# A change to a kernel

A Trainium2 kernel in raw Bass. Each change is traced through the code before it is run; then its result is given, and at the end why.

## The inputs

From the reference program:

~~~python
kernel_name = 'mk_pixart_resid_d2_seqx_r8_7bfd85'
~~~

The reference program's inputs, by name, type and shape:

~~~text
x: float32 [2, 512, 128]
cond_1024: float32 [2, 128]
ctx_1024: float32 [2, 154, 128]
mask_BxS_bf0: bool [2, 512]
mask_BxS2_bf0: bool [2, 154]
L0_xcond_n1_w: float32 [6, 256, 128]
L0_xcond_n1_b: float32 [6, 256]
L0_xcond_n2_w: float32 [6, 256, 128]
L0_xcond_n2_b: float32 [6, 256]
L0_xcond_n3_w: float32 [6, 256, 128]
L0_xcond_n3_b: float32 [6, 256]
L0_xcond_qkv_w: float32 [6, 384, 128]
L0_xcond_so_w: float32 [6, 128, 128]
L0_xcond_cq_w: float32 [6, 128, 128]
L0_xcond_ck_w: float32 [6, 128, 128]
L0_xcond_cv_w: float32 [6, 128, 128]
L0_xcond_co_w: float32 [6, 128, 128]
L0_xcond_f1_w: float32 [6, 512, 128]
L0_xcond_f1_b: float32 [6, 512]
L0_xcond_f2_w: float32 [6, 128, 512]
L0_xcond_f2_b: float32 [6, 128]
L0_ffn_ln_gamma: float32 [128]
L0_ffn_ln_beta: float32 [128]
L0_ffn_gate_w: float32 [8, 128]
L0_ffn_w1: float32 [8, 256, 128]
L0_ffn_w2: float32 [8, 128, 256]
L1_xcond_W_att: float32 [256, 128]
L1_xcond_V_att: float32 [128, 1]
L1_xcond_Wi: float32 [256, 384]
L1_xcond_Uh: float32 [128, 384]
L1_xcond_b: float32 [384]
L1_ffn_gate_w: float32 [128, 8]
L1_ffn_sh_gate: float32 [128, 256]
L1_ffn_sh_up: float32 [128, 256]
L1_ffn_sh_down: float32 [256, 128]
L1_ffn_rt_gate: float32 [8, 128, 256]
L1_ffn_rt_up: float32 [8, 128, 256]
L1_ffn_rt_down: float32 [8, 256, 128]
~~~

## The kernel

This version passes the check below. Parts that the changes do not touch are left out, as marked.

~~~python
from contextlib import ExitStack
import numpy as np
import concourse.bass as bass
from concourse import mybir
FP32 = mybir.dt.float32
BF16 = mybir.dt.bfloat16
ALU = mybir.AluOpType
ACT = mybir.ActivationFunctionType
AX = mybir.AxisListType
P = 128
B, S, S2, D = 2, 512, 154, 128
NL, H, HD = 6, 16, 8
DFF = 512
NE, FE = 8, 256
EPS = 1e-5
NT = B * S // P
TB = S // P
TAIL = 32
SC = P + TAIL
NEG = -1.0e30
ONES = float(np.array([0x3F803F80], np.uint32).view(np.float32)[0])
SCALE = 1.0 / float(np.sqrt(np.float32(HD)))
# ... lines 23 to 37 stand in the diff
ITEMS = [(0, "k", 0), (1, "q", 0), (1, "k", 0), (2, "q", 1), (2, "k", 1), (3, "q", 0), (4, "q", 1)]
ITEM_L = len(ITEMS)
RD_L, RD_AT = 7, [1, 3, 5, 6, 7]
# ... lines 41 to 47 stand in the diff
    ctx = ExitStack()
    with ctx:
        def sb(name, shape, dt=FP32):
            return ctx.enter_context(nc.sbuf_tensor(name, shape, dt))
        def sem(name):
            return ctx.enter_context(nc.semaphore(name))
        bank = [ctx.enter_context(nc.psum_tensor(f"bank{i}", [P, 512], FP32)) for i in range(8)]
        scratch = nc.dram_tensor("stack_scratch", (2, NSLOT, P, 2, S), BF16, kind="Internal").ap()
        ident = sb("ident", [P, P])
# ... lines 57 to 61 left out
        XN = sb("XN", [P, NT, D])
        XT = sb("XT", [P, B * S])
        condT = sb("condT", [P, B])
        ctxT = sb("ctxT", [P, B, SC])
# ... lines 66 to 69 left out
        stacks = sb("stacks", [P, 2, H * B * S // 2])
# ... lines 71 to 73 left out
        AD = sb("AD", [P, NL, 3, 2, B])
        ADL = sb("ADL", [P, 3, 2, B])
        WA = sb("WA", [P, 12 * D])
# ... lines 77 to 96 stand in the diff
        mask_raw = mask_words.bitcast(mybir.dt.uint8)
        orec = sb("orec", [P, 2, UH, TB])
        att = sb("att", [P, NT, D])
        attT = XT
        HL = share[:, 0:4 * B * S].rearrange("p (n t) -> p n t", t=S)
        H0 = stacks[:, :, :].rearrange("p a n -> p (a n)").rearrange("p (n t) -> p n t", t=S)
        HT = stacks[:, :, :].rearrange("p a n -> p (a n)")[:, 0:(2 * NE + 2) * S].rearrange("p (n t) -> p n t", t=S)
        RT = att[:, :, :].rearrange("p t d -> p (t d)")
        sg = PTT
        gb = sb("gb", [P, 2])
        mg = sb("mg", [P, 2, NE])
# ... lines 108 to 120 stand in the diff
        th = work[:, KB:2 * KB].rearrange("p (b s) -> p b s", b=B)
        ex = work[:, 2 * KB:3 * KB].rearrange("p (b s) -> p b s", b=B)
        EW = work[:, 3 * KB:6 * KB].rearrange("p (b g s) -> p b g s", b=B, g=3)
        prod = work[:, 6 * KB:9 * KB].rearrange("p (g b s) -> p g b s", b=B, g=3)
# ... lines 125 to 145 left out
        small_in = sem("small_in")
        scan_in = sem("scan_in")
        expert_in = sem("expert_in")
        expert2_in = sem("expert2_in")
        wa_in, wf_in = sem("wa_in"), sem("wf_in")
        const_ready, stack_ones = sem("const_ready"), sem("stack_ones")
        mask_ready, mask_dma = sem("mask_ready"), sem("mask_dma")
        ad_ps, ad_ready, adl_ready = sem("ad_ps"), sem("ad_ready"), sem("adl_ready")
        dve_step = sem("dve_step")
        pool_step = sem("pool_step")
        ln_st, ln_rs, ln_xn = sem("ln_st"), sem("ln_rs"), sem("ln_xn")
        tp_ps, xt_ready = sem("tp_ps"), sem("xt_ready")
        qk_ps, rot_done, hi_done, r1_done, mid_done, lo_done = [
            sem(n) for n in ("qk_ps", "rot_done", "hi_done", "r1_done", "mid_done", "lo_done")]
# ... lines 160 to 166 stand in the diff
        out_done, x_done = sem("out_done"), sem("x_done")
        rt_ready, rt_step, rt_exp, lg_ps = [sem(n) for n in ("rt_ready", "rt_step", "rt_exp", "lg_ps")]
        up_ps, up_ready, hid_ready, down_ps, weighed = [sem(n) for n in ("up_ps", "up_ready", "hid_ready", "down_ps", "weighed")]
        ep_ps, ep_ready, gx_ps, gx_ready, gx_zero, gs_ready, ho_ready, ho_ps = [
            sem(n) for n in ("ep_ps", "ep_ready", "gx_ps", "gx_ready", "gx_zero", "gs_ready", "ho_ready", "ho_ps")]
        u_ps, u_ready, h_new, gate_ps, hb_ready = [sem(n) for n in ("u_ps", "u_ready", "h_new", "gate_ps", "hb_ready")]
        th_ready, score_ps, max_ready, ex_ready = [[sem(f"{n}{b}") for b in range(B)]
                                                   for n in ("th_ready", "score_ps", "max_ready", "ex_ready")]
        dot_ready = [sem(f"dot_ready{g}") for g in range(3)]
        erec_ready, r_scaled, r_pre, r_ready, z_scaled, z_pre, z_ready = [
            sem(n) for n in ("erec_ready", "r_scaled", "r_pre", "r_ready", "z_scaled", "z_pre", "z_ready")]
        hh_ready, q_ready, ca_ready, c_pre, c_ready, zt_ready, omz_ready, zh_ready, hz_ready = [
            sem(n) for n in ("hh_ready", "q_ready", "ca_ready", "c_pre", "c_ready", "zt_ready", "omz_ready", "zh_ready", "hz_ready")]
        apart_dve, apart_pe, apart_sp = sem("apart_dve"), sem("apart_pe"), sem("apart_sp")
        block = ctx.enter_context(nc.Block())
        NSMALL = 10
        def wcol(k):
            return WA[:, k * D:(k + 1) * D]
# ... lines 185 to 190 stand in the diff
            nc.gpsimd.memset(GX[:, :, 3, :], 0.0)
            nc.gpsimd.memset(GX[:, S:S + U, 0:3, :], 0.0).then_inc(gx_zero, 1)
            inverse_root(LN0 + 3)
# ... lines 194 to 202 left out
                    g.wait_ge(hb_ready, blk * U + (k + 1) * half_u)
                    nc.gpsimd.tensor_copy(GS[:, k * half_u:(k + 1) * half_u, :, :],
                                          GX[:, bass.ds(blk * U + (U + k * half_u), half_u), :, :]).then_inc(gs_ready, 1)
# ... lines 206 to 211 stand in the diff
                                     bias=gb[:, 1:2]).then_inc(rt_ready, 1)
            act.wait_ge(rt_step, 1)
            nc.scalar.activation(lg[:, 2, :, :], lg[:, 1, :, :], ACT.Exp).then_inc(rt_exp, 1)
# ... lines 215 to 219 left out
            nc.scalar.copy(EP, bank[0][:, 0:B * S2].rearrange("p (b s) -> p b s", b=B)).then_inc(ep_ready, 1)
            for b in range(B):
                nc.scalar.copy(EW[:, b, :, :], bank[1 + 6 * b][:, 0:3 * S2].rearrange("p (g s) -> p g s", g=3)).then_inc(ep_ready, 1)
            for n in range(3 * B):
                b, gate = n // 3, n % 3
                act.wait_ge(gx_ps, n + 1)
                nc.scalar.activation(GX[:, 0:S, gate, b], bank[2 + n % 5][:, :], ACT.Identity,
                                     bias=sbias[:, gate:gate + 1]).then_inc(gx_ready, 1)
# ... lines 228 to 246 left out
            for b in range(B):
                act.wait_ge(tp_ps, TP0 + 4 * B + b + 1)
                nc.scalar.copy(RT[:, b * S:(b + 1) * S], bank[b][:, :]).then_inc(rt_ready, 1)
# ... lines 250 to 254 left out
        def post_vector(v, link, run_norm):
# ... lines 256 to 266 left out
            def weigh(n_experts, comb, done):
                groups = -(-n_experts // 4)
                for j in range(NT):
                    for q in range(groups):
                        v.wait_ge(down_ps, done + j * groups + q + 1)
                        for e in range(4 * q, min(4 * q + 4, n_experts)):
                            src = bank[6 + (j * groups + q) % 2][:, (e % 4) * D:(e % 4 + 1) * D]
# ... lines 274 to 282 left out
            v.wait_ge(ln_xn, XN0 + NT)
# ... lines 284 to 287 left out
            V.tensor_tensor(lg[:, 1, :, :], lg[:, 0, :, :], wide(small[:, 0, :]), ALU.subtract).then_inc(rt_step, 1)
# ... lines 289 to 291 left out
            link(V.tensor_tensor(lg[:, 3, :, :], lg[:, 2, :, :], wide(small[:, 2, :]), ALU.mult))
            first_greatest(lg[:, 3, :, :], small[:, 3, :], lg[:, 4, :, :], small[:, 4, :], lg[:, 5, :, :])
            link(V.scalar_tensor_tensor(out=lg[:, 6, :, :], in0=lg[:, 5, :, :], scalar=-2.0, in1=lg[:, 3, :, :],
                                        op0=ALU.mult, op1=ALU.add))
            first_greatest(lg[:, 6, :, :], small[:, 5, :], lg[:, 7, :, :], small[:, 6, :], lg[:, 8, :, :])
            link(V.tensor_tensor(lg[:, 5, :, :], lg[:, 5, :, :], lg[:, 8, :, :], ALU.add))
# ... lines 298 to 304 stand in the diff
            weigh(NE, lg[:, 9, :, :], 0)
            run_norm(XI, XN, LN0 + 3)
            scan_vector(v)
            for b in range(B):
                v.wait_ge(ho_ps, b + 1)
                x = XI[:, TB * b:TB * (b + 1), :]
                link(V.tensor_tensor(x, x, bank[b][:, :].rearrange("p (t d) -> p t d", t=TB), ALU.add))
# ... lines 312 to 318 left out
            for j in range(NT):
                V.tensor_scalar(Y[:, j, :], XN[:, j, :], small[:, 3, j:j + 1], None, ALU.mult).then_inc(ln_xn, 1)
            for b in range(B):
                for n in range(b * N1, (b + 1) * N1):
                    v.wait_ge(up_ready, B * N0 + n + 1)
                    if n == N1:
                        v.wait_ge(down_ps, 2 * NT + 3 * TB)
                    V.tensor_tensor(HT[:, n % N1, :], sg[:, n % 2, :], bank[3 + 2 * (n % 2)][:, :], ALU.mult).then_inc(hid_ready, 1)
                for j in range(TB * b, TB * (b + 1)):
                    for q in range(3):
                        v.wait_ge(down_ps, 2 * NT + j * 3 + q + 1)
                        for e in range(4 * q, min(4 * q + 4, NE + 1)):
                            src = bank[6 + (j * 3 + q) % 2][:, (e % 4) * D:(e % 4 + 1) * D]
# ... lines 332 to 339 left out
        def scan_vector(v):
# ... lines 341 to 343 left out
            with v.Fori(0, S // U) as blk:
                for k in range(U):
                    n = blk * U + (k + 1)
                    before = HR[:, (k - 1) % U, :]
                    def dot(gate, b, scale):
                        V.scalar_tensor_tensor(out=prod[:, gate, b, :], in0=ex[:, b, :], scalar=scale, in1=EW[:, b, gate, :],
                                               op0=ALU.mult, op1=ALU.mult, accum_out=gr[:, gate, b:b + 1]).then_inc(dot_ready[gate], 1)
# ... lines 351 to 353 left out
                    V.tensor_scalar(hhalf[:, :], before, 0.5, None, ALU.mult).then_inc(hh_ready, 1)
                    for b in range(B):
                        v.wait_ge(score_ps[b], n)
                        V.tensor_reduce(nm[:, b:b + 1], bank[b][:, 0:S2], AX.X, ALU.max, negate=True).then_inc(max_ready[b], 1)
# ... lines 358 to 363 left out
                    TT(hb[:, :, :], bank[2][:, 0:4 * B].rearrange("p (g b) -> p g b", b=B), GS[:, k, :, :], ALU.add).then_inc(hb_ready, 1)
# ... lines 365 to 401 left out
        def post_tensor(pe, turn):
            mm = nc.tensor.matmul
# ... lines 404 to 457 left out
            with pe.Fori(0, S // U) as blk:
                for k in range(U):
# ... lines 460 to 462 left out
                    mm(bank[3][:, 0:B], watt[:, 0, :], h, start=True, stop=True).then_inc(u_ps, 1)
                    mm(bank[2][:, 0:B], uh[:, 0:D], h, start=True, stop=True)
                    for b in range(B):
                        pe.wait_ge(th_ready[b], n)
                        mm(bank[b][:, 0:S2], vrep[:, :], th[:, b, :], start=True, stop=True).then_inc(score_ps[b], 1)
# ... lines 468 to 482 left out
            for b in range(B):
                for n in range(b * N1, (b + 1) * N1):
# ... lines 485 to 487 left out
                    cols = slice((c % 2) * P, (c % 2 + 1) * P)
                    src = (RT if c < 2 * NE else XT)[:, b * S:(b + 1) * S]
                    mm(bank[2 + 2 * (n % 2)][:, :], EWA[:, c // 2, cols], src, start=True, stop=True)
                    mm(bank[3 + 2 * (n % 2)][:, :], EWB[:, c // 2, cols], src, start=True, stop=True).then_inc(up_ps, 1)
# ... lines 492 to 494 left out
        def _(sp):
            for dst, src in ((XI[:, :, :], x_d.rearrange("b (t p) d -> p (b t) d", p=P)),
                             (ident[:, :], ident_d), (condT[:, :], cond_d), (rot[:, :, :], rot_d),
                             (ctxT[:, :, 0:S2], ctx_d.rearrange("b d s -> d b s")),
                             (rev[:, :, :], rev_d), (NW[:, :, :], nw_d), (NB[:, :, :], nb_d),
                             (mask_words[0:1, 0:B * S // 4], mask_d),
                             (mask_words[0:1, B * S // 4:(B * S + B * S2) // 4], mask2_d)):
                sp.dma_start(dst, src).then_inc(small_in, 16)
# ... lines 503 to 515 stand in the diff
                sp.sem_inc(apart_sp, 1)
                k0 = 0 if kinds[0][0] == "q" else 1
                for s in range(NSLOT):
                    if len(kinds) == 2:
                        src = parts[:, j, :, :, :].rearrange("p k c t -> p (k c) t")
                        step = 3 + K_PART[s] - Q_PART[s]
                        src = src[:, Q_PART[s]:Q_PART[s] + step + 1:step, 0:n]
                        dst = scratch[j, s, :, :, 0:n]
                    else:
                        src = parts[:, j, k0, (Q_PART, K_PART)[k0][s], 0:n]
                        dst = scratch[j, s, :, k0, 0:n]
                    sp.dma_start(dst, src).then_inc(stack_wr, 16)
                sp.wait_ge(stack_wr, (l * PARTS_L + i + 1) * NSLOT * 16)
                sp.sem_inc(apart_sp, 1)
                for kind, dst in kinds:
                    sp.dma_start(dst, scratch[j, :, :, 0 if kind == "q" else 1, 0:n].rearrange(
                        "s (d h) t -> (s d) h t", h=H)).then_inc(stack_rd, 16)
                sp.wait_ge(stack_rd, (l * RD_L + RD_AT[i]) * 16)
                sp.sem_inc(apart_sp, 1)
            def maxima(l, u):
                b, h0 = (u % NU) // (H // UH), UH * (u % (H // UH))
                sp.wait_ge(m_ready, (l * UNIT_L + u + 1) * 2)
                sp.sem_inc(apart_sp, 1)
# ... lines 539 to 541 left out
                sp.wait_ge(m_dma, (l * UNIT_L + u + 1) * 32)
                sp.sem_inc(apart_sp, 1)
            with sp.Fori(0, NL) as l:
                sp.wait_ge(ln_st, l * LN_L + 1)
                sp.sem_inc(apart_sp, 1)
                sp.dma_start(WA[:, :], wa_d[bass.ds(l, 1), :, :].rearrange("a p n -> p (a n)")).then_inc(wa_in, 16)
                sp.wait_ge(layer_done, l + 1)
# ... lines 549 to 565 stand in the diff
                sp.dma_start(dst, src).then_inc(expert_in, 16)
            for b in range(B):
                sp.wait_ge(x_done, b + 1)
                sp.dma_start(out_d[b].rearrange("(t p) d -> p t d", p=P), XI[:, TB * b:TB * (b + 1), :]).then_inc(out_done, 16)
# ... lines 570 to 586 stand in the diff
                nc.gpsimd.tensor_tensor(rstd[:, :], vpe[:, :], half[:, :], ALU.pow).then_inc(ln_rs, 1)
            inverse_root(1)
            g.wait_ge(ad_ready, 2)
# ... lines 590 to 597 left out
        def _(act):
# ... lines 599 to 605 left out
            with act.Fori(0, NL) as l:
                def item_cols(m):
                    i, kind, b = ITEMS[m]
                    return i % 2, 0 if kind == "q" else 1, B * SC if i == 0 else S
                def high(m):
                    j, k, n = item_cols(m)
                    act.wait_ge(rot_done, l * ITEM_L + m + 1)
                    if ITEMS[m][0] >= 2:
                        act.wait_ge(stack_wr, (l * PARTS_L + ITEMS[m][0] - 1) * NSLOT * 16)
                    nc.scalar.copy(parts[:, j, k, 0, 0:n], rF[:, m % 3, 0:n]).then_inc(hi_done, 1)
                def middle(m):
                    j, k, n = item_cols(m)
                    act.wait_ge(r1_done, l * ITEM_L + m + 1)
                    nc.scalar.copy(parts[:, j, k, 1, 0:n], rA[:, m % 3, 0:n]).then_inc(mid_done, 1)
# ... lines 620 to 631 left out
                nc.scalar.copy(VC[:, :, :, 0:HD], bank[6][:, 0:B * D].rearrange("p (b h d) -> p b h d", b=B, h=H)).then_inc(v_ready, 1)
# ... lines 633 to 639 left out
                def self_values(b):
                    act.wait_ge(v_ps, l * V_L + 3 + b)
                    nc.scalar.copy(VP[:, TB * b:TB * (b + 1), :, 0:HD],
                                   bank[6 + b][:, :].rearrange("p (t h d) -> p t h d", t=TB, h=H)).then_inc(v_ready, 1)
                rotations([0, 1, 2, 3, 4], {3: lambda: self_values(0)})
                self_values(1)
# ... lines 646 to 682 stand in the diff
                norm(1)
                rotations([5, 6])
                attention(1)
# ... lines 686 to 692 left out
        def _(v):
# ... lines 694 to 699 left out
            def layer_norm(src, dst):
# ... lines 701 to 707 left out
                V.tensor_scalar(vpe[:, :], mv[:, :, 1], EPS, None, ALU.add).then_inc(ln_st, 1)
                yield
                for j in range(NT):
                    V.tensor_scalar(dst[:, j, :], src[:, j, :], mv[:, j, 0:1], rstd[:, j:j + 1],
                                    ALU.subtract, ALU.mult).then_inc(ln_xn, 1)
                yield
            def run_norm(src, dst, n):
                steps = layer_norm(src, dst)
# ... lines 716 to 722 stand in the diff
            V.tensor_scalar(mask_row[0:1, 0:B * S], mask_raw[0:1, 0:B * S], NEG, None, ALU.mult).then_inc(mask_ready, 1)
            for b in range(B):
                V.tensor_scalar(mask_row[0:1, B * S + b * SC:B * S + b * SC + S2],
                                mask_raw[0:1, B * S + b * S2:B * S + (b + 1) * S2], NEG, None, ALU.mult).then_inc(mask_ready, 1)
# ... lines 727 to 731 left out
            V.tensor_scalar(ad[:, :, 0, :], ad[:, :, 0, :], 1.0, None, ALU.add).then_inc(ad_ready, 2)
            v.wait_ge(ln_xn, NT)
            v.sem_inc(layer_done, 1)
            before = chain["n"]
            with v.Fori(0, NL) as l:
                chain["base"] = l * DVE_L + before
                chain["n"] = 0
                def item_cols(m):
                    i, kind, b = ITEMS[m]
                    return i % 2, 0 if kind == "q" else 1, B * SC if i == 0 else S
                def rotate(m):
# ... lines 743 to 756 left out
                    V.tensor_tensor(rF[:, r, 0:n], rA[:, r, 0:n], rB[:, r, 0:n], ALU.add).then_inc(rot_done, 1)
                def residue(m):
# ... lines 759 to 761 left out
                    V.tensor_tensor(rA[:, m % 3, 0:n], rF[:, m % 3, 0:n], parts[:, j, k, 0, 0:n], ALU.subtract).then_inc(r1_done, 1)
# ... lines 763 to 773 left out
                            residue(ms[k - 1])
                        if k >= 2:
                            low(ms[k - 2])
# ... lines 777 to 791 stand in the diff
                                        orec[:, u % 2, :, :].unsqueeze(3).to_broadcast([P, UH, TB, HD]),
                                        ALU.mult).then_inc(att_ready, 1)
                    def maxima(u):
                        ku = kind * NU + u
# ... lines 796 to 806 stand in the diff
                            u, hl = slot // UH, slot % UH
                            if hl == 0 and kind * NU + u >= 2:
                                v.wait_ge(m_ps, l * UNIT_L + kind * NU + u - 1)
                            if kind == 0:
                                for qt in range(TB):
                                    n = TB * slot + qt
                                    v.wait_ge(s1_ps, l * S1_L + n + 1)
                                    V.tensor_reduce(nmax[:, u % 2, hl * TB + qt:hl * TB + qt + 1], bank[2 + n % 2][:, :],
                                                    AX.X, ALU.max, negate=True).then_inc(s1_max, 1)
                            else:
                                for qp in range(2):
                                    n = B * H * TB + 2 * slot + qp
                                    v.wait_ge(s1_ps, l * S1_L + n + 1)
# ... lines 820 to 828 stand in the diff
                run_norm(Y, XN, l * LN_L + 2)
                rotations([0, 1, 2, 3, 4])
                attention(0)
                run_norm(Y, XN, l * LN_L + 3)
# ... lines 833 to 846 left out
        def _(pe):
            mm = nc.tensor.matmul
# ... lines 849 to 854 left out
            pe.wait_ge(const_ready, 2)
            pe.wait_ge(ad_ready, 2)
            def turn(src, xn_before, dst=bank, after=None):
                for b in range(B):
                    for t in range(TB):
                        j = TB * b + t
# ... lines 861 to 867 stand in the diff
                    c = 2 + 2 * (m % 2)
                    if m >= 2:
                        pe.wait_ge(rot_done, l * ITEM_L + m - 1)
                    n = B * SC if i == 0 else S
                    mm(bank[c][:, 0:n], wcol(pair[0]), src, start=True, stop=True)
                    mm(bank[c + 1][:, 0:n], wcol(pair[1]), src, start=True, stop=True).then_inc(qk_ps, 1)
                def attention(kind):
                    k_stack = KS if kind == 0 else KC
                    def first(j, i):
                        b, h = j // H, j % H
                        if kind == 0:
# ... lines 879 to 881 left out
                            mm(bank[2 + n % 2][:, :], QS[0:ROWS1, b, h, i * P:(i + 1) * P],
                               KS[0:ROWS1, b, h, :], start=True, stop=True).then_inc(s1_ps, 1)
                        else:
# ... lines 885 to 887 left out
                            ins = mm(bank[2 + n % 2][:, 256 * (i % 2):256 * (i % 2) + S2],
                                     QS[0:ROWS1, b, h, i * P:(i + 1) * P],
                                     KC[0:ROWS1, h, b * SC:b * SC + S2], start=True, stop=True)
                            if i % 2:
# ... lines 892 to 905 stand in the diff
                            if j % UH == 0:
                                pe.wait_ge(s2_exp, l * S2_L + n - 1)
# ... lines 908 to 979 stand in the diff
                project(0, (CK, CKR), ctxT[:, :, :].rearrange("p b s -> p (b s)"))
                for b in range(B):
                    ins = mm(bank[6][:, b * D:(b + 1) * D], ctxT[:, b, 0:P], wcol(CV), start=True, stop=True)
# ... lines 983 to 1037 left out
    return rot.reshape(P, 2, S), np.eye(P, dtype=np.float32), np.ascontiguousarray(rev)
def layout(a):
# ... lines 1040 to 1055 left out
    rot, ident, rev = tables()
# ... lines 1057 to 1085 left out
~~~

## The check

Each version is built for the chip and then run in the instruction-level simulator with its race detector on. The run must end, and the outputs must be finite and agree with the reference within bounds. A version can fail by a data race, a semaphore race, a deadlock, NaN or inf, wrong values, a read of memory that it has not written, or a refusal by the build. The simulator fills memory that was never written with NaN and refuses most reads of bytes that still belong to an earlier tile. The race detector takes semaphore waits and drains, with what follows from them, as order. Queue order serves between TensorE's matmuls and transposes, except in the row-tile case below; on another engine it does not order a compute instruction's write after an earlier compute instruction's read, whatever the distance. It also counts as data races, when nothing orders them, two engines on one PSUM bank and 32-partition quadrant, reads included; two matmuls from different row tiles of one tiling mode into one bank and quadrant; and two Pool instructions in which different Q7 cores both read or both write the same 16 partitions, the cores being counted from each operand's start partition. A wait on an engine's compute instruction covers its earlier compute instructions. Most reads of SBUF or PSUM bytes last written under another tensor's name are refused, padding included.

## Change 1, to the kernel above

~~~diff
--- before.py
+++ after.py
@@ -23,15 +23,18 @@
 Q_PART = [0, 1, 2, 0, 1, 0]
 K_PART = [0, 0, 0, 1, 1, 2]
 NSLOT = len(Q_PART)
-MASK_ROW = NSLOT * HD
-MAX_ROW = MASK_ROW + 1
-ROWS1 = MASK_ROW + 1
-ROWS2 = MAX_ROW + 2
+PROD = NSLOT * HD
+MASK_ROW = 64
+MAX_ROW = 96
+ROWS1 = MAX_ROW
 WQ, WQR, WK, WKR, WV, WO, CQ, CQR, CK, CKR, CV, CO = range(12)
-LEAD = 6
+LEAD = [6, 8]
 UH = 4
 NU = B * H // UH
 NPT = 3
+PT_AT = [0, 2, 5, 9]
+PT_TILES = 14
+HC = 32
 U = 32
 LN_L, XN_L, TP_L = 3, 3 * NT, 3 * B
 PARTS_L = 5
@@ -41,7 +44,8 @@
 S1_L = B * H * TB + B * H * 2
 S2_L = B * H * TB + B * H + NU
 V_L, VR_L, UNIT_L = 4, 7, 2 * NU
-PV_L = B * H + NU
+STEPS = B * H + TB - 1
+PV_L = STEPS + NU
 DVE_L = 35
 def build(nc, x_d, cond_d, ctx_d, mask_d, mask2_d, rot_d, ident_d, rev_d, nw_d, nb_d, wa_d, wf_d, f1b_d, f2b_d,
           gb_d, mg_d, w1_d, w2_d, watt_d, vatt_d, wi_d, uh_d, sb_d, rgate_d, eg_d, eu_d, ed_d, out_d):
@@ -77,20 +81,21 @@
         WF = sb("WF", [P, 2 * DFF])
         F1B = sb("F1B", [P, 4])
         F2B = sb("F2B", [P, D])
-        QS = stacks[0:ROWS2, 0, :].bitcast(BF16).rearrange("p (b h t) -> p b h t", b=B, h=H)
-        KS = stacks[0:ROWS2, 1, :].bitcast(BF16).rearrange("p (b h t) -> p b h t", b=B, h=H)
+        QS = stacks[0:P, 0, :].bitcast(BF16).rearrange("p (b h t) -> p b h t", b=B, h=H)
+        KS = stacks[0:P, 1, :].bitcast(BF16).rearrange("p (b h t) -> p b h t", b=B, h=H)
         cstack = sb("cstack", [P, H * B * SC // 2])
-        KC = cstack[0:ROWS2, :].bitcast(BF16).rearrange("p (h t) -> p h t", h=H)
+        KC = cstack[0:P, :].bitcast(BF16).rearrange("p (h t) -> p h t", h=H)
         parts = sb("parts", [P, 2, 2, 3, S], BF16)
         work = sb("work", [P, 9 * S])
         rA, rB, rF = [work[:, 3 * S * i:3 * S * (i + 1)].rearrange("p (r t) -> p r t", r=3) for i in range(3)]
         VP = sb("VP", [P, NT, H, HD + 1])
         VC = sb("VC", [P, B, H, HD + 1])
-        VT = sb("VT", [P, B, H // UH, UH, HD + 1])
+        VT = sb("VT", [P, B, H // UH, UH, HC])
         nmax = sb("nmax", [P, 2, UH * TB])
         mrow = sb("mrow", [UH * TB, 2, 2, P], BF16)
-        ring = sb("ring", [P, NPT * TB * S])
-        PT = ring[:, :].rearrange("p (n k q) -> p n k q", n=NPT, k=TB)
+        ring = sb("ring", [P, PT_TILES * S])
+        PT = ring[:, :].rearrange("p (n q) -> p n q", q=S)
+        OT = XN[:, :, :].rearrange("p (u t) d -> p u (t d)", u=2)
         PTT = sb("PTT", [P, 2, S])
         mask_row = PTT[0:1, :, :].rearrange("p a n -> p (a n)").bitcast(BF16)[:, 0:B * S + B * SC]
         mask_words = XN[0:1, :, :].rearrange("p a n -> p (a n)").bitcast(mybir.dt.int32)[:, 0:(B * S + B * S2) // 4]
@@ -108,13 +113,14 @@
         EWA = ring[:, 0:(NE + 1) * FE].rearrange("p (e f) -> p e f", f=FE)
         EWB = ring[:, (NE + 1) * FE:2 * (NE + 1) * FE].rearrange("p (e f) -> p e f", f=FE)
         EWD = cstack[:, 0:2 * (NE + 1) * D].rearrange("p (n d) -> p n d", d=D)
-        lg = sb("lg", [P, 10, NT, NE])
+        lg = work[:, 9 * B * S2:9 * B * S2 + 10 * NT * NE].rearrange("p (n t e) -> p n t e", n=10, t=NT)
         small = sb("small", [P, 8, NT])
-        watt = sb("watt", [P, 2, D])
+        late = parts[:, :, :, :, :].rearrange("p j k c t -> p (j k c t)").bitcast(FP32)
+        watt = late[:, 0:2 * D].rearrange("p (k d) -> p k d", k=2)
         vatt = sb("vatt", [P, 1])
         vrep = sb("vrep", [P, P])
-        wi = sb("wi", [P, 2, 3 * D])
-        uh = sb("uh", [P, 3 * D])
+        wi = late[:, 2 * D:8 * D].rearrange("p (k d) -> p k d", k=2)
+        uh = late[:, 8 * D:11 * D]
         sbias = sb("sbias", [P, 3])
         KB = B * S2
         EP = work[:, 0:KB].rearrange("p (b s) -> p b s", b=B)
@@ -160,7 +166,8 @@
         stack_wr, stack_rd = sem("stack_wr"), sem("stack_rd")
         v_ps, v_ready = sem("v_ps"), sem("v_ready")
         s1_ps, s1_max, m_ps, m_ready, m_dma = [sem(n) for n in ("s1_ps", "s1_max", "m_ps", "m_ready", "m_dma")]
-        s2_ps, s2_exp, pv_done, att_ready = [sem(n) for n in ("s2_ps", "s2_exp", "pv_done", "att_ready")]
+        s2_ps, s2_exp, pv_done, ot_ready, ot_ps, att_ready = [
+            sem(n) for n in ("s2_ps", "s2_exp", "pv_done", "ot_ready", "ot_ps", "att_ready")]
         at_ps, at_ready, pr_ps, x_ready = [sem(n) for n in ("at_ps", "at_ready", "pr_ps", "x_ready")]
         f1_ps, h_ready, f2_ps = [sem(n) for n in ("f1_ps", "h_ready", "f2_ps")]
         layer_done = sem("layer_done")
@@ -185,6 +192,12 @@
         LN0, XN0, TP0 = 1 + NL * LN_L, NT * (1 + NL * LN_L), NL * TP_L
         N0 = 2 * NE
         N1 = 2 * (NE + 1)
+        ATTENDED = B * H + 2
+        def slots(kind):
+            return B * H + LEAD[kind] + (6 if kind == 0 else 3)
+        def evacuated(kind, slot):
+            u4 = slot - LEAD[kind] - (UH + TB if kind == 0 else UH + 1)
+            return u4 // UH if u4 >= 0 and u4 % UH == 0 and u4 // UH < NU else None
         def post_gpsimd(g, inverse_root):
             inverse_root(LN0 + 1)
             inverse_root(LN0 + 2)
@@ -206,6 +219,7 @@
             inverse_root(LN0 + 4)
         def post_scalar(act, turned):
             turned(TP0)
+            act.wait_ge(scan_in, 16 * 7)
             for b in range(B):
                 act.wait_ge(tp_ps, TP0 + B + b + 1)
                 nc.scalar.activation(RT[:, b * S:(b + 1) * S], bank[b][:, :], ACT.Identity, scale=gb[:, 0:1],
@@ -298,7 +312,7 @@
             link(V.tensor_tensor(lg[:, 9, :, :], lg[:, 5, :, :], lg[:, 3, :, :], ALU.mult))
             v.wait_ge(scan_in, 16 * 7)
             V.tensor_copy(vrep[:, :], vatt[:, 0:1].to_broadcast([P, P]))
-            V.tensor_scalar(uh[:, :], uh[:, :], 0.5, None, ALU.mult)
+            V.tensor_scalar(uh, uh, 0.5, None, ALU.mult)
             V.tensor_scalar(wi[:, :, 0:2 * D], wi[:, :, 0:2 * D], 0.5, None, ALU.mult)
             V.tensor_scalar(sbias[:, 0:2], sbias[:, 0:2], 0.5, None, ALU.mult)
             V.tensor_copy(HR[:, U - 1, :], condT[:, :]).then_inc(h_new, 1)
@@ -503,13 +517,11 @@
             sp.wait_ge(mask_ready, 3)
             sp.wait_ge(const_ready, 1)
             sp.wait_ge(stack_ones, 1)
-            for h in range(H):
-                for b in range(B):
-                    sp.dma_start(KS[MASK_ROW:MASK_ROW + 1, b, h, :], mask_row[0:1, b * S:(b + 1) * S]).then_inc(mask_dma, 16)
-                sp.dma_start(KC[MASK_ROW:MASK_ROW + 1, h, :], mask_row[0:1, B * S:]).then_inc(mask_dma, 16)
-            for dst, src in ((gb[:, :], gb_d), (mg[:, :, :], mg_d), (watt[:, :, :], watt_d), (vatt[:, :], vatt_d),
-                             (wi[:, :, :], wi_d), (uh[:, :], uh_d), (sbias[:, :], sb_d)):
-                sp.dma_start(dst, src).then_inc(scan_in, 16)
+            for b in range(B):
+                sp.dma_start(KS[MASK_ROW:MASK_ROW + 1, b, :, :],
+                             mask_row[0:1, b * S:(b + 1) * S].unsqueeze(1).to_broadcast([1, H, S])).then_inc(mask_dma, 16)
+            sp.dma_start(KC[MASK_ROW:MASK_ROW + 1, :, :],
+                         mask_row[0:1, B * S:].unsqueeze(1).to_broadcast([1, H, B * SC])).then_inc(mask_dma, 16)
             def stack(l, i, n, kinds):
                 j = i % 2
                 sp.wait_ge(lo_done, l * ITEM_L + RD_AT[i])
@@ -549,17 +561,20 @@
                 sp.sem_inc(apart_sp, 1)
                 for dst, src in ((WF, wf_d), (F1B, f1b_d), (F2B, f2b_d)):
                     sp.dma_start(dst[:, :], src[bass.ds(l, 1), :, :].rearrange("a p n -> p (a n)")).then_inc(wf_in, 16)
-                stack(l, 0, B * SC, [("k", KC[0:MASK_ROW, :, :])])
+                stack(l, 0, B * SC, [("k", KC[0:PROD, :, :])])
                 for b in range(B):
-                    stack(l, 1 + b, S, [("q", QS[0:MASK_ROW, b, :, :]), ("k", KS[0:MASK_ROW, b, :, :])])
+                    stack(l, 1 + b, S, [("q", QS[0:PROD, b, :, :]), ("k", KS[0:PROD, b, :, :])])
                 for u in range(NU):
                     maxima(l, u)
                 for b in range(B):
-                    stack(l, 3 + b, S, [("q", QS[0:MASK_ROW, b, :, :])])
+                    stack(l, 3 + b, S, [("q", QS[0:PROD, b, :, :])])
                 for u in range(NU, 2 * NU):
                     maxima(l, u)
             sp.wait_ge(layer_done, NL + 1)
             sp.dma_start(EWA[:, 0:NE, :], w1_d).then_inc(expert_in, 16)
+            for dst, src in ((gb[:, :], gb_d), (mg[:, :, :], mg_d), (watt[:, :, :], watt_d), (vatt[:, :], vatt_d),
+                             (wi[:, :, :], wi_d), (uh, uh_d), (sbias[:, :], sb_d)):
+                sp.dma_start(dst, src).then_inc(scan_in, 16)
             sp.dma_start(EWD[:, 0:2 * NE, :], w2_d).then_inc(expert_in, 16)
             sp.wait_ge(down_ps, 2 * NT)
             for dst, src in ((EWA, eg_d), (EWB, eu_d), (EWD, ed_d)):
@@ -570,17 +585,22 @@
             sp.wait_ge(out_done, 16 * B)
         @block.gpsimd
         def _(g):
-            nc.gpsimd.memset(cstack[0:ROWS2, :], ONES)
-            nc.gpsimd.memset(stacks[0:ROWS2, 0, :], ONES).then_inc(const_ready, 1)
+            done = {"n": 0}
+            def settled(ins):
+                done["n"] += 1
+                ins.then_inc(pool_step, 1)
+                g.wait_ge(pool_step, done["n"])
+            settled(nc.gpsimd.memset(stacks[MASK_ROW:MAX_ROW, 0, :], ONES))
+            settled(nc.gpsimd.memset(stacks[MAX_ROW:P, 0, :], 0.0))
+            settled(nc.gpsimd.memset(cstack[MAX_ROW:P, :], ONES))
+            settled(nc.gpsimd.memset(cstack[0:MAX_ROW, :], 0.0))
             nc.gpsimd.memset(half[:, :], -0.5)
             nc.gpsimd.memset(VP[:, :, :, :], 1.0)
             nc.gpsimd.memset(VC[:, :, :, :], 1.0)
-            nc.gpsimd.memset(VT[:, :, :, :, :], 0.0).then_inc(pool_step, 1)
-            g.wait_ge(pool_step, 1)
+            settled(nc.gpsimd.memset(VT[:, :, :, :, :], 0.0))
             for r in range(UH):
-                nc.gpsimd.memset(VT[TAIL * r:TAIL * (r + 1), :, :, r, HD:HD + 1], 1.0).then_inc(pool_step, 1)
-                g.wait_ge(pool_step, r + 2)
-            nc.gpsimd.memset(ctxT[:, :, S2:SC], 0.0).then_inc(const_ready, 1)
+                settled(nc.gpsimd.memset(VT[TAIL * r:TAIL * (r + 1), :, :, r, HD:HD + 1], 1.0))
+            nc.gpsimd.memset(ctxT[:, :, S2:SC], 0.0).then_inc(const_ready, 2)
             g.wait_ge(const_ready, 2)
             def inverse_root(n):
                 g.wait_ge(ln_st, n)
@@ -646,37 +666,43 @@
                 def attention(kind):
                     def attended(b):
                         act.wait_ge(at_ps, l * 2 * B + kind * B + b + 1)
-                        nc.scalar.copy(attT[:, b * S:(b + 1) * S], bank[b][:, :]).then_inc(at_ready, 1)
-                    for slot in range(B * H + LEAD + 3):
-                        j = slot - LEAD
-                        if slot == 26:
+                        nc.scalar.copy(attT[:, b * S:(b + 1) * S], bank[1 - b][:, :]).then_inc(at_ready, 1)
+                    for slot in range(slots(kind)):
+                        j = slot - LEAD[kind]
+                        u = evacuated(kind, slot)
+                        if u is not None:
+                            ku = kind * NU + u
+                            act.wait_ge(pv_done, l * PV_L + (UH * u + UH + TB - 1 if kind == 0 else STEPS + u + 1))
+                            if ku >= 2:
+                                act.wait_ge(ot_ps, l * UNIT_L + ku - 1)
+                            nc.scalar.copy(OT[:, u % 2, :], bank[6 + u % 2][:, :]).then_inc(ot_ready, 1)
+                        if slot == ATTENDED + 1:
                             attended(0)
                         if not 0 <= j < B * H:
                             continue
-                        head = kind * B * H + j
                         u = j // UH
                         if kind == 0:
                             for kc in range(TB):
                                 act.wait_ge(s2_ps, l * S2_L + TB * j + kc + 1)
-                                if kc == 0 and head >= NPT:
-                                    act.wait_ge(pv_done, l * PV_L + head - NPT + 1)
-                                nc.scalar.activation(PT[:, j % NPT, kc, :], bank[4 + kc % 2][:, :], ACT.Exp,
+                                if kc == 0 and j >= 2:
+                                    act.wait_ge(pv_done, l * PV_L + j - 1)
+                                nc.scalar.activation(PT[:, PT_AT[kc] + j % (kc + 2), :], bank[4 + kc % 2][:, :], ACT.Exp,
                                                      scale=SCALE).then_inc(s2_exp, 1)
                         else:
                             base = B * H * TB + (UH + 1) * u
                             if j % UH == 0:
                                 act.wait_ge(s2_ps, l * S2_L + base + 1)
                                 if u >= 2:
-                                    act.wait_ge(pv_done, l * PV_L + B * H + u - 1)
+                                    act.wait_ge(pv_done, l * PV_L + STEPS + u - 1)
                                 nc.scalar.activation(PTT[:, u % 2, :], bank[4 + base % 2][:, :], ACT.Exp,
                                                      scale=SCALE).then_inc(s2_exp, 1)
                             n = base + 1 + j % UH
                             act.wait_ge(s2_ps, l * S2_L + n + 1)
                             if u >= NPT:
-                                act.wait_ge(pv_done, l * PV_L + B * H + u - NPT + 1)
+                                act.wait_ge(pv_done, l * PV_L + STEPS + u - NPT + 1)
                             else:
-                                act.wait_ge(pv_done, l * PV_L + B * H)
-                            nc.scalar.activation(PT[:, u % NPT, j % UH, :], bank[4 + n % 2][:, :], ACT.Exp,
+                                act.wait_ge(pv_done, l * PV_L + STEPS)
+                            nc.scalar.activation(PT[:, u % NPT * UH + j % UH, :], bank[4 + n % 2][:, :], ACT.Exp,
                                                  scale=SCALE).then_inc(s2_exp, 1)
                     attended(1)
                 attention(0)
@@ -716,7 +742,9 @@
                 next(steps)
                 v.wait_ge(ln_rs, n)
                 next(steps)
-            V.memset(stacks[0:ROWS2, 1, :], ONES).then_inc(stack_ones, 1)
+            V.memset(stacks[32:MASK_ROW, 0, :], 0.0)
+            V.memset(stacks[0:MAX_ROW, 1, :], 0.0)
+            V.memset(stacks[MAX_ROW:P, 1, :], ONES).then_inc(stack_ones, 1)
             v.wait_ge(small_in, 16 * NSMALL)
             v.wait_ge(const_ready, 2)
             link(V.memset(mask_row[:, :], NEG))
@@ -777,15 +805,13 @@
                 def update(kind, b):
                     v.wait_ge(pr_ps, l * 2 * B + kind * B + b + 1)
                     y = Y[:, TB * b:TB * (b + 1), :]
-                    ins = V.tensor_tensor(y, y, bank[b][:, :].rearrange("p (t d) -> p t d", t=TB), ALU.add)
-                    return ins
+                    return V.tensor_tensor(y, y, bank[1 - b][:, :].rearrange("p (t d) -> p t d", t=TB), ALU.add)
                 def attention(kind):
                     def normalise(u):
                         ku = kind * NU + u
                         b, h0 = u // (H // UH), UH * (u % (H // UH))
-                        v.wait_ge(pv_done, l * PV_L + (UH * (u + 1) if kind == 0 else B * H + u + 1))
-                        o = bank[6 + u % 2][:, 0:UH * TB * (HD + 1)].rearrange(
-                            "p (h t c) -> p h t c", h=UH, t=TB)
+                        v.wait_ge(ot_ps, l * UNIT_L + ku + 1)
+                        o = bank[0][:, :].rearrange("p (t h c) -> p h t c", h=UH, t=TB)
                         link(V.reciprocal(orec[:, u % 2, :, :], o[:, :, :, HD]))
                         V.tensor_tensor(att[:, TB * b:TB * (b + 1), h0 * HD:(h0 + UH) * HD].rearrange("p t (h d) -> p h t d", h=UH),
                                         o[:, :, :, 0:HD],
@@ -796,11 +822,11 @@
                         v.wait_ge(m_ps, l * UNIT_L + ku + 1)
                         if ku >= 2:
                             v.wait_ge(m_dma, (l * UNIT_L + ku - 1) * 32)
-                        m = bank[6 + u % 2][0:UH * TB, 256:256 + P]
+                        m = bank[1][0:UH * TB, 0:P]
                         V.tensor_copy(mrow[:, u % 2, 0, :], m).then_inc(m_ready, 1)
                         v.wait_ge(m_ready, (l * UNIT_L + ku) * 2 + 1)
                         V.tensor_tensor(mrow[:, u % 2, 1, :], m, mrow[:, u % 2, 0, :], ALU.subtract).then_inc(m_ready, 1)
-                    for slot in range(B * H + LEAD + 3):
+                    for slot in range(slots(kind)):
                         if slot >= 5 and slot % UH == 5 % UH and (slot - 5) // UH < NU:
                             maxima((slot - 5) // UH)
                         if slot < B * H:
@@ -820,9 +846,10 @@
                                     V.tensor_reduce(nmax[:, u % 2, hl * TB + 2 * qp:hl * TB + 2 * qp + 2],
                                                     bank[2 + n % 2][:, :].rearrange("p (t k) -> p t k", t=2)[:, :, 0:S2],
                                                     AX.X, ALU.max, negate=True).then_inc(s1_max, 1)
-                        if slot >= 11 and slot % UH == 11 % UH:
-                            normalise((slot - 11) // UH)
-                        if slot == 28:
+                        u = evacuated(kind, slot - 1)
+                        if u is not None:
+                            normalise(u)
+                        if slot == ATTENDED + 2:
                             update(kind, 0).then_inc(x_ready, 1)
                     link(update(kind, 1))
                     v.wait_ge(x_ready, l * 2 + kind + 1)
@@ -861,7 +888,7 @@
                         pe.wait_ge(ln_xn, xn_before + j + 1)
                         ins = nc.tensor.transpose(bank[b][:, t * P:(t + 1) * P], src[:, j, :], ident[:, :])
                     ins.then_inc(tp_ps, 1)
-            pe.wait_ge(mask_dma, 48 * H)
+            pe.wait_ge(mask_dma, 48)
             with pe.Fori(0, NL) as l:
                 def project(m, pair, src):
                     i, kind, b = ITEMS[m]
@@ -892,14 +919,14 @@
                                 ins.then_inc(s1_ps, 1)
                     def second(j, i):
                         b, h, u = j // H, j % H, j // UH
-                        q = QS[0:ROWS2, b, h, :]
+                        q = QS[0:P, b, h, :]
                         if j % UH == 0 and i == 0:
                             pe.wait_ge(m_dma, (l * UNIT_L + kind * NU + u + 1) * 32)
                         if kind == 0:
                             n = TB * j + i
                             if n >= 2:
                                 pe.wait_ge(s2_exp, l * S2_L + n - 1)
-                            mm(bank[4 + n % 2][:, :], KS[0:ROWS2, b, h, i * P:(i + 1) * P], q,
+                            mm(bank[4 + n % 2][:, :], KS[0:P, b, h, i * P:(i + 1) * P], q,
                                start=True, stop=True).then_inc(s2_ps, 1)
                         elif i == 0:
                             n = B * H * TB + (UH + 1) * u
@@ -908,72 +935,85 @@
                                 pe.sem_inc(apart_pe, 1)
                                 for hl in range(UH):
                                     ins = mm(bank[4 + n % 2][TAIL * hl:TAIL * (hl + 1), :],
-                                             KC[0:ROWS2, h + hl, b * SC + P:(b + 1) * SC],
-                                             QS[0:ROWS2, b, h + hl, :], start=True, stop=True)
+                                             KC[0:P, h + hl, b * SC + P:(b + 1) * SC],
+                                             QS[0:P, b, h + hl, :], start=True, stop=True)
                                 ins.then_inc(s2_ps, 1)
                             n += 1 + j % UH
                             pe.wait_ge(s2_exp, l * S2_L + n - 1)
-                            mm(bank[4 + n % 2][:, :], KC[0:ROWS2, h, b * SC:b * SC + P], q,
+                            mm(bank[4 + n % 2][:, :], KC[0:P, h, b * SC:b * SC + P], q,
                                start=True, stop=True).then_inc(s2_ps, 1)
-                    def values(j, qt):
-                        b, h, u, hl = j // H, j % H, j // UH, j % UH
+                    def bank_free(u):
+                        if kind * NU + u >= 2:
+                            pe.wait_ge(ot_ready, l * UNIT_L + kind * NU + u - 1)
+                    def values_self(step):
+                        pairs = [(step - kc, kc) for kc in range(TB) if 0 <= step - kc < B * H]
+                        if step % UH == 0 and step < B * H:
+                            bank_free(step // UH)
+                        pe.wait_ge(s2_exp, l * S2_L + max(TB * j + kc for j, kc in pairs) + 1)
+                        for j, kc in pairs:
+                            hl = j % UH
+                            ins = mm(bank[6 + j // UH % 2][HC * hl:HC * hl + HD + 1, :], VP[:, TB * (j // H) + kc, j % H, :],
+                                     PT[:, PT_AT[kc] + j % (kc + 2), :], start=(kc == 0), stop=(kc == TB - 1))
+                        ins.then_inc(pv_done, 1)
+                    def values_cross(u):
+                        b, g = u // (H // UH), u % (H // UH)
+                        bank_free(u)
+                        pe.wait_ge(s2_exp, l * S2_L + B * H * TB + (UH + 1) * (u + 1))
+                        mm(bank[6 + u % 2][:, :], VT[:, b, g, :, :].rearrange("p r c -> p (r c)"), PTT[:, u % 2, :],
+                           start=True, stop=False)
+                        for r in range(UH):
+                            ins = mm(bank[6 + u % 2][HC * r:HC * r + HD + 1, :], VC[:, b, UH * g + r, :],
+                                     PT[:, u % NPT * UH + r, :], start=False, stop=True)
+                        ins.then_inc(pv_done, 1)
+                    def turn_values(u):
                         ku = kind * NU + u
-                        cols = slice(qt * P, (qt + 1) * P)
-                        o = bank[6 + u % 2][:, 0:UH * TB * (HD + 1)].rearrange("p (h t c) -> p h t c", h=UH, t=TB)
-                        if kind == 0:
-                            if qt == 0:
-                                if hl == 0:
-                                    pe.wait_ge(m_ready, (l * UNIT_L + ku + 1) * 2)
-                                pe.wait_ge(s2_exp, l * S2_L + TB * (j + 1))
-                            for kc in range(TB):
-                                ins = mm(o[:, hl, qt, :], PT[:, j % NPT, kc, cols], VP[:, TB * b + kc, h, :],
-                                         start=(kc == 0), stop=(kc == TB - 1))
-                            if qt == TB - 1:
-                                ins.then_inc(pv_done, 1)
-                        elif hl == UH - 1:
-                            if qt == 0:
-                                pe.wait_ge(m_ready, (l * UNIT_L + ku + 1) * 2)
-                                pe.wait_ge(s2_exp, l * S2_L + B * H * TB + (UH + 1) * (u + 1))
-                            mm(o[:, :, qt, :], PTT[:, u % 2, cols], VT[:, b, u % (H // UH), :, :], start=True, stop=False)
-                            for r in range(UH):
-                                ins = mm(o[:, r, qt, :], PT[:, u % NPT, r, cols], VC[:, b, h - hl + r, :],
-                                         start=False, stop=(r == UH - 1))
-                            if qt == TB - 1:
-                                ins.then_inc(pv_done, 1)
+                        pe.wait_ge(ot_ready, l * UNIT_L + ku + 1)
+                        if ku >= 1:
+                            pe.wait_ge(att_ready, l * UNIT_L + ku)
+                        for t in range(TB):
+                            ins = nc.tensor.transpose(bank[0][:, t * P:(t + 1) * P], OT[:, u % 2, t * P:(t + 1) * P], ident[:, :])
+                        ins.then_inc(ot_ps, 1)
                     def attended(b):
                         pe.wait_ge(att_ready, l * UNIT_L + kind * NU + (b + 1) * (H // UH))
+                        if b == 0:
+                            pe.wait_ge(m_ready, (l * UNIT_L + (kind + 1) * NU) * 2)
                         for t in range(TB):
-                            ins = nc.tensor.transpose(bank[b][:, t * P:(t + 1) * P], att[:, TB * b + t, :], ident[:, :])
+                            ins = nc.tensor.transpose(bank[1 - b][:, t * P:(t + 1) * P], att[:, TB * b + t, :], ident[:, :])
                         ins.then_inc(at_ps, 1)
                     def output(b):
                         pe.wait_ge(at_ready, l * 2 * B + kind * B + b + 1)
                         for t in range(TB):
-                            ins = mm(bank[b][:, t * P:(t + 1) * P], attT[:, b * S + t * P:b * S + (t + 1) * P],
+                            ins = mm(bank[1 - b][:, t * P:(t + 1) * P], attT[:, b * S + t * P:b * S + (t + 1) * P],
                                      wcol(WO if kind == 0 else CO), start=True, stop=True)
                         ins.then_inc(pr_ps, 1)
-                    for slot in range(B * H + LEAD + 3):
-                        if slot == 25:
+                    for slot in range(slots(kind)):
+                        if slot == ATTENDED:
                             attended(0)
-                        if slot == 27:
+                        if slot == ATTENDED + 1:
                             output(0)
+                        j = slot - LEAD[kind]
                         for i in range(TB):
                             if slot < B * H:
                                 if i == 0 and slot % H == 0:
                                     at = RD_AT[(1 if kind == 0 else 3) + slot // H]
                                     pe.wait_ge(stack_rd, (l * RD_L + at) * 16)
                                 first(slot, i)
-                            if 0 <= slot - LEAD < B * H:
-                                second(slot - LEAD, i)
-                            if 0 <= slot - LEAD - 1 < B * H:
-                                values(slot - LEAD - 1, i)
+                            if 0 <= j < B * H:
+                                second(j, i)
+                        if kind == 0 and 1 <= j <= STEPS:
+                            values_self(j - 1)
+                        if kind == 1 and j >= UH and j % UH == 0 and j // UH <= NU:
+                            values_cross(j // UH - 1)
                         if slot >= UH and slot % UH == 0 and slot // UH <= NU:
                             u = slot // UH - 1
                             ku = kind * NU + u
                             pe.wait_ge(s1_max, l * S1_L + (TB * UH * (u + 1) if kind == 0 else B * H * TB + 2 * UH * (u + 1)))
-                            if ku >= 2:
-                                pe.wait_ge(att_ready, l * UNIT_L + ku - 1)
-                            nc.tensor.transpose(bank[6 + u % 2][0:UH * TB, 256:256 + P], nmax[:, u % 2, :],
-                                                ident[:, :]).then_inc(m_ps, 1)
+                            if ku >= 1:
+                                pe.wait_ge(m_ready, (l * UNIT_L + ku) * 2)
+                            nc.tensor.transpose(bank[1][0:UH * TB, 0:P], nmax[:, u % 2, :], ident[:, :]).then_inc(m_ps, 1)
+                        u = evacuated(kind, slot)
+                        if u is not None:
+                            turn_values(u)
                     attended(1)
                     output(1)
                 pe.wait_ge(wa_in, (l + 1) * 16)
~~~

### Trace

1. The hunks in order.
 - Constants: PROD=48, MASK_ROW=64, MAX_ROW=96, ROWS1=96, LEAD=[6,8], PT_AT/PT_TILES, HC=32, STEPS=35, PV_L=43.
 - Buffers: QS/KS/KC take 128 rows, VT is padded to 32, ring becomes 14 tiles, OT aliases XN.
 - Post buffers: lg moves into work; watt, wi and uh move into parts.
 - New semaphores ot_ready and ot_ps; helpers slots and evacuated; a scan_in wait in post_scalar; uh loses its slice.
 - SP: three broadcast mask DMAs; the scan_in loads move after layer_done NL+1; stack targets become 0:PROD.
 - Pool and DVE: new memsets, Pool's through settled.
 - ACT: copies banks 6/7 to OT; new PT indices; attended on bank 1-b.
 - DVE: normalise reads bank 0, maxima reads bank 1.
 - PE: mask wait 48, values_self, values_cross, turn_values, reordered slots.

2. Space. Ring grows 1024 words (4096 B) and VT 2·4·4·23 = 736 words (2944 B). Removed: lg 2560 B, watt 1024, wi 3072, uh 1536. The net is negative, so no space refusal.

3. Stack rows: is every row of the 128-row contraction written and neutral?
 - Q: 0..47 by DMA; 32..63 zeroed by DVE first, so 48..63 are zero; 64..95 ones; 96..127 zero, then the maxima.
 - K: 0..95 zero, row 64 the mask, 96..127 ones. KC matches.
 - Products: 48..63 give 0, 64 gives the mask, 65..95 give 1·0, 96 and up give maxima·1 and 0·1.
 Q rows 0..31 have no memset, but `QS[0:PROD, b, :, :]` fills them before `stack_rd` lets PE read. `first` takes 96 rows, clear of the maxima. The maxima destination lines are left out.

4. Pool memsets at starts 64, 96, 96, 0: each is `settled`, which waits on pool_step 1..4. half, VP and VC start at 0 like the one before. VT is step 5 and the four VT slices 6..9, each waited. ctxT gives const_ready 2, which satisfies SP's wait for 1 and the others' for 2, and follows all of it. The DVE memsets precede stack_ones on the same engine, and that wait covers them.

5. Mask DMA: source [1,16,512] with step 0 against KS[64:65,b,:,:] [1,16,512]; then [1,16,320], since 1344-1024=320. Only the source repeats, which the Trainium skill permits. Three DMAs give 48, the PE value.

6. PT ring: does an exp overwrite a tile still being read? Tile kc has kc+2 copies, at 0..1, 2..4, 5..8, 9..13. Head j overwrites head j-kc-2, read in step (j-kc-2)+kc = j-2, which is pv_done j-1. ACT waits `l * PV_L + j - 1` for j≥2. Heads 0 and 1 follow ACT's earlier evacuation wait on the previous layer's last cross unit. Cross uses 12 tiles after pv_done STEPS, then STEPS+u-2, which covers unit u-3. The ring holds.

7. values_self. Step 0: pair (0,0), wait s2_exp 1. Step 5: heads 5,4,3,2 with kc 0..3, max 4·5+0, wait 21; 18, 15 and 12 are covered. Step 34: head 31, kc 3, wait 128. Does interleaving break accumulation? The zero region is bank × 32-partition quadrant in the Trainium skill's PSUM page; heads hl 0..3 sit in separate quadrants, and a 9-row output touches one. Head j+8 is next in that bank and quadrant. Closed.

8. Banks 6/7. Unit u ends at step 4u+6, pv_done 4u+7, the value ACT waits for (UH·u+7). Unit u+2 starts at step 4u+8 after `bank_free` waits ot_ready for ku-2. ACT reads all 128 rows while only 9 of 32 per quadrant are written. Are the others NaN? self_values copies `bank[6 + b][:, :]` whole just before, so V projections filled both banks under the same names. The stale values are finite, and normalise uses only columns 0..8 of each 32. The first values write follows those ACT reads through s2_exp.

9. values_cross: VT as [128, 128] with start=True writes the whole bank; four start=False matmuls add on rows 32r..32r+8, whose bits are set. PTT is filled by all four tail outputs. VT is zero outside its own r block, so the sums are right. Output partition 32r+c agrees with `"p (t h c) -> p h t c"` after turning. The fp32 operands with 9 columns at partition 96 lie on a legal column tile start.

10. OT on XN. ACT writes after turned waited on tp_ps, so PE has read XN. OT[u%2] is rewritten after ot_ps ku-1, unit ku-2. The next norm on DVE follows normalise of every unit, which waits ot_ps ku+1. A hidden later reader of XN cannot be checked; the printed norms rewrite it.

11. Bank 0: turn_values waits att_ready ku, the previous unit's DVE read. attended(1) follows att_ready of all eight. Bank 1: each maxima transpose waits m_ready 2·ku; attended(0) waits all of the kind's m_ready. DVE update(0) then reads bank 1, and later writers follow the norm. orec[u%2]: writing unit u follows ot_ps, which followed att_ready of u-1, so u-2's read is ordered although the queue alone would not do it.

12. Deadlock, kind 0. Evacuation slots are 14,18,…,42; slots(0)=44, DVE uses slot 43. PE slot 4u+13 issues step 4u+6; its scores need exps of head 4u+7, ACT slot 4u+13, before the copy at 4u+14. bank_free for unit u+2 comes at PE slot 4u+15. turn at 4u+14 needs DVE normalise u-1 at slot 4u+11. second for unit u at 4u+6 needs maxima at DVE slot 4u+5, whose transpose is at PE slot 4u+4. No cycle.

13. Kind 1: values_cross(u) at slot 4u+12 needs exps through ACT slot 4u+11. Evacuation at 4u+13, last 41; slots(1)=43, DVE 42. Does ACT wait ahead of PE? PTT of unit u needs cross u-2, issued at slot 4u+4, before its use at 4u+8. attended(0) at 34 needs maxima at DVE slot 33, fed by PE slot 32. ACT copies at 35, PE outputs at 35, DVE updates at 36. All move forward.

14. Post part. late needs 1408 of 3072 words in parts; SP has waited stack_wr and layer_done. gb: ACT now waits scan_in 112. rt_ready carries that to PE. DVE keeps its scan_in wait before halving. lg spans words 2772..3411 of 4608 in work, past prod's end at 9·KB; a further alias in left-out lines 125-145 could overlap, but none is printed. PE's first watt reads are left out.

15. Forecast. The riskiest new access is the ACT read of the full bank 6/7 beside interleaved accumulation, closed by the `self_values` fill, `pv_done` and `bank_free`. OT over XN is next, closed by ot_ps. No printed line shows a fault; what remains is hidden aliases and waits. A pass is expected.

Verdict before the run: it passes the check (chance of passing: 77 in 100).

### Result

The version passed the check.

## Why change 1 passed

A near version failed with a data race:

~~~text
RaceCondition: Serialization hazard (Pool instruction with Q7 core 4 writing SBUF partitions 64-79 then Pool instruction with Q7 core 0 writing SBUF partitions 64-79): the earlier instruction is Pool instruction #5 and engine Pool is only synchronized with Pool instructions through #4 when the current instruction issues; two Q7 cores both reading, or both writing, the same 16 SBUF partitions at the same time can corrupt data and hang the Pool engine (seen on trn2 hardware). Make the Pool engine wait for the earlier instruction's completion before it issues the current one.
Earlier instruction:
I-441 :  PL Memset out=[dt.float32@cstack_set:[[2560, 96], [1, 2560]]] mode=Const constant=0 
[cut]
~~~

From that version to this one:

~~~diff
--- before.py
+++ after.py
@@ -220,4 +220,5 @@
         def post_scalar(act, turned):
             turned(TP0)
+            act.wait_ge(scan_in, 16 * 7)
             for b in range(B):
                 act.wait_ge(tp_ps, TP0 + B + b + 1)
@@ -585,17 +586,20 @@
         @block.gpsimd
         def _(g):
-            nc.gpsimd.memset(cstack[0:MAX_ROW, :], 0.0)
-            nc.gpsimd.memset(cstack[MAX_ROW:P, :], ONES)
-            nc.gpsimd.memset(stacks[MASK_ROW:MAX_ROW, 0, :], ONES)
-            nc.gpsimd.memset(stacks[MAX_ROW:P, 0, :], 0.0).then_inc(const_ready, 1)
+            done = {"n": 0}
+            def settled(ins):
+                done["n"] += 1
+                ins.then_inc(pool_step, 1)
+                g.wait_ge(pool_step, done["n"])
+            settled(nc.gpsimd.memset(stacks[MASK_ROW:MAX_ROW, 0, :], ONES))
+            settled(nc.gpsimd.memset(stacks[MAX_ROW:P, 0, :], 0.0))
+            settled(nc.gpsimd.memset(cstack[MAX_ROW:P, :], ONES))
+            settled(nc.gpsimd.memset(cstack[0:MAX_ROW, :], 0.0))
             nc.gpsimd.memset(half[:, :], -0.5)
             nc.gpsimd.memset(VP[:, :, :, :], 1.0)
             nc.gpsimd.memset(VC[:, :, :, :], 1.0)
-            nc.gpsimd.memset(VT[:, :, :, :, :], 0.0).then_inc(pool_step, 1)
-            g.wait_ge(pool_step, 1)
+            settled(nc.gpsimd.memset(VT[:, :, :, :, :], 0.0))
             for r in range(UH):
-                nc.gpsimd.memset(VT[TAIL * r:TAIL * (r + 1), :, :, r, HD:HD + 1], 1.0).then_inc(pool_step, 1)
-                g.wait_ge(pool_step, r + 2)
-            nc.gpsimd.memset(ctxT[:, :, S2:SC], 0.0).then_inc(const_ready, 1)
+                settled(nc.gpsimd.memset(VT[TAIL * r:TAIL * (r + 1), :, :, r, HD:HD + 1], 1.0))
+            nc.gpsimd.memset(ctxT[:, :, S2:SC], 0.0).then_inc(const_ready, 2)
             g.wait_ge(const_ready, 2)
             def inverse_root(n):
~~~

The easiest place to break is the Pool start-up, where the memsets of `stacks` and `cstack` now begin at partitions 64, 96, 96 and 0 instead of both at 0. Cores are counted from the operand's start, so `cstack[0:MAX_ROW, :]` gives partitions 64-79 to core 4, while `stacks[MASK_ROW:MAX_ROW, 0, :]` gives the same partitions to core 0.

The near version issued these memsets with no wait between them. Its message names the constant-0 write of 96 rows of cstack by core 4, then core 0 writing 64-79. The second instruction's text is cut; of the memsets before the first wait, only the `stacks` one starting at 64, two instructions later, gives core 0 those partitions.

The passing version sends each through `settled`, whose `g.wait_ge(pool_step, done["n"])` holds Pool until the instruction completes, with counts 1 to 4. The unsettled `half`, `VP` and `VC` memsets begin at row 0, as the settled one before them does, so the map stays the same. The VT memset (5) and its four slices (6 to 9) are settled too.

The deciding rule is in the check and the message: two cores may not both write the same 16 partitions unordered. The Trainium skill's GPSIMD page adds that consecutive Pool instructions are no barrier between Q7 cores.

On a chip. No chip run of this version is shown, and a pass in the simulator leaves that open.

The trace in hindsight. Step 4 decided it: it lists the starts "64, 96, 96, 0" and the pool_step counts 1 to 4, 5 and 6 to 9. It does not spell out which cores meet on partitions 64-79, and step 15 ranked the bank 6/7 read as riskier; the near run points to the Pool memsets.



The recounted figures hold: 43 for PV_L, waits 21 and 128, evacuation slots 14 to 42 and 13 to 41, 2772 to 3411 for lg. The simulator pass settles the open doubts of steps 10 and 14 about hidden readers and aliases for this run only. Steps 3, 10 and 14 rested partly on left-out lines, as did step 8 for what filled the banks.

To carry over. When a change gives consecutive Pool memsets different start partitions, recount which Q7 core writes each group of 16 from each operand's own start, and look for a completion wait wherever two different cores meet on one group.
